# A change to a kernel

A Trainium2 kernel in raw Bass. Each change is traced through the code before it is run; then its result is given, and at the end why.

## The inputs

From the reference program:

~~~python
kernel_name = 'mk_audio_tower_d1_tok_audfeat256_r4_e3303e'
~~~

The reference program's inputs, by name, type and shape:

~~~text
x: float32 [32, 1, 10240]
L0_tok_conv0_w: float32 [128, 1, 10]
L0_tok_conv0_b: float32 [128]
L0_tok_conv1_w: float32 [128, 128, 8]
L0_tok_conv1_b: float32 [128]
L0_tok_conv2_w: float32 [128, 128, 4]
L0_tok_conv2_b: float32 [128]
L0_tok_conv3_w: float32 [128, 128, 4]
L0_tok_conv3_b: float32 [128]
L0_tok_n0_w: float32 [128]
L0_tok_n0_b: float32 [128]
L0_tok_n1_w: float32 [128]
L0_tok_n1_b: float32 [128]
L0_tok_n2_w: float32 [128]
L0_tok_n2_b: float32 [128]
L0_tok_n3_w: float32 [128]
L0_tok_n3_b: float32 [128]
L0_tok_n4_w: float32 [128]
L0_tok_n4_b: float32 [128]
L0_tok_mlp_w1: float32 [128, 512]
L0_tok_mlp_b1: float32 [512]
L0_tok_mlp_w2: float32 [512, 512]
L0_tok_mlp_b2: float32 [512]
L0_tok_mlp_w3: float32 [512, 1]
L0_tok_mlp_b3: float32 [1]
L0_attn_W_qkv: float32 [64, 192]
L0_attn_b_qkv: float32 [192]
L0_attn_W_out: float32 [64, 64]
L0_attn_b_out: float32 [64]
L0_ffn_route_id: int32 [64]
L0_ffn_Wi: float32 [128, 64]
L0_ffn_bi: float32 [128]
L0_ffn_Wr: float32 [2, 16, 128, 128]
L0_ffn_br: float32 [2, 16, 128]
L0_ffn_Ws: float32 [2, 1, 128, 128]
L0_ffn_bs: float32 [2, 1, 128]
L0_ffn_Wo: float32 [64, 128]
L0_ffn_bo: float32 [64]
~~~

## The kernel

This version passes the check below. Parts that the changes do not touch are left out, as marked.

~~~python
from contextlib import ExitStack
import numpy as np
import concourse.bass as bass
from concourse import mybir
F32 = mybir.dt.float32
F32R = mybir.dt.float32r
I32 = mybir.dt.int32
ALU = mybir.AluOpType
ACT = mybir.ActivationFunctionType
AX = mybir.AxisListType.X
B, L = 32, 10240
C = 128
GB = 4
NG = B // GB
T0, T1, T2, T3 = 2048, 512, 256, 128
PH = 8
NW = T0 // PH
TAPS0, STRIDE0, PAD0 = 10, 5, 3
KX = TAPS0 * PH
KQ = KX + PH
K0 = KQ + 1
N = 2 * NW
W1P = T1 // 2 + 2
W2P = T2 + 2
DM = 512
MC = DM // C
TN = T3 // 2
D = 64
TOPK = T3 // 2
RG = 2
NR = GB * RG
TOK = 64
E = 16
EPS, TEMP = 1e-5, 1e-5
NEG = -3.0e38
IDENT, TRI, SHIFT, MEANS, ONES = 0, 128, 256, 384, 512
RAMP = 640
PHASE = RAMP + TN + 1
SAME = PHASE + PH
HALF = SAME + KQ
ROWNO = HALF + 32
NCONST = ROWNO + 1
CEN = TAPS0 + 4
GAIN, OFFS = CEN, CEN + 5
MB1, MB2, MW3 = CEN + 10, CEN + 14, CEN + 18
BS, BI, B3 = CEN + 22, CEN + 24, CEN + 25
NVEC = CEN + 26
def at(group, per, k):
    i, off = group
    c = off * per + k
    return c if i is None else i * per + c
def build(nc, a):
    with ExitStack() as ctx:
        def sb(name, shape, dt=F32):
            return ctx.enter_context(nc.sbuf_tensor(name, shape, dt))
        def ps(name):
            return ctx.enter_context(nc.psum_tensor(name, [128, 512], F32))
        def sem(name):
            return ctx.enter_context(nc.semaphore(name))
# ... lines 60 to 79 left out
        ws = sb("ws", [128, 2, 128])
        brt = sb("brt", [E, 2, 128])
        brh, brl = sb("brh", [E, 2, 128], F32R), sb("brl", [E, 2, 128], F32R)
# ... lines 83 to 99 left out
        KINDS = (1, 2, 3, 4)
        WIDE = {1: 512, 2: 512, 3: 512, 4: GB * TN}
# ... lines 102 to 146 left out
        u = [ub[:, n, :] for n in range(3)]
        wr = sb("wr", [128, NR, 2, 128])
        res = sb("res", [128, GB, D])
        wc_raw = g2[:, :, :].rearrange("p m (t c) -> p (m t) c", c=128)
        m1raw = g1[0]
        m2raw = wr[:, :, :, :].rearrange("p (k n) l c -> p k (n l c)", k=MC)
        pF, pC = ps("pF"), [ps(f"pC{n}") for n in range(3)]
        pM = [ps("pM0"), ps("pM1")]
        pT = [ps("pT0"), ps("pT1")]
        var_bank = {1: pC, 2: [pC[2]], 3: [pM[0]], 4: [pM[1]]}
        s_const, s_wcload, s_small = sem("const_loaded"), sem("conv_weights_loaded"), sem("small_weights_loaded")
        s_mlpw, s_setup, s_dset = sem("mlp_weights_loaded"), sem("setup_pe"), sem("setup_dve")
        s_rows, s_ready = sem("ones_rows_set"), sem("buffers_set")
        s_w0l, s_wcc, s_wch, s_wcl = (sem(x) for x in ("w0_low", "conv_weights_centred", "conv_weights_high", "conv_weights_low"))
        s_rest = sem("later_weights_ready")
        s_x = [sem(f"x_loaded{k}") for k in range(2)]
        s_quad, s_quadx, s_var0, s_eps0 = sem("quad"), sem("quad_times_x"), sem("var0"), sem("eps0")
        s_rstd0, s_rst0w, s_rb0 = sem("rstd0"), sem("rstd0_spread"), sem("rstd0_on_rows")
        s_xs, s_xh, s_xl = sem("x_scaled"), sem("x_high"), sem("x_low")
        s_c0, s_h0h, s_h0l, s_pad0 = sem("conv0"), sem("h0_high"), sem("h0_low"), sem("h0_pads")
        s_c1, s_c2, s_c3 = sem("conv1"), sem("conv2"), sem("conv3")
        s_conv = {1: s_c1, 2: s_c2, 3: s_c3}
        s_pad1, s_pad2 = sem("h1_pads"), sem("h2_pads")
        ns = {n: {x: sem(f"n{n}_{x}") for x in ("y", "sq", "var", "eps", "rstd", "rb", "z", "act", "hi", "lo")}
              for n in KINDS}
        PER = {1: 4, 2: 2, 3: 1, 4: 1}
        s_ft, s_fsum, s_fmean, s_ftc = sem("fT"), sem("f_sum"), sem("f_mean"), sem("fT_centred")
        s_m1, s_g1, s_g1h, s_g1l = sem("mlp1"), sem("gelu1"), sem("gelu1_high"), sem("gelu1_low")
        s_m2, s_g2, s_g2sum, s_m3, s_exp3, s_sig = sem("mlp2"), sem("gelu2"), sem("gelu2_summed"), sem("mlp3"), sem("exp3"), sem("sigmoid")
        s_tot, s_impn, s_cum, s_over, s_wm = sem("total"), sem("imp_normed"), sem("cumsum"), sem("over"), sem("wmat_product")
        s_wmat, s_pool, s_hb = sem("wmat"), sem("pooled"), sem("h_plus_bout")
        s_ln, s_lr, s_lx, s_lxp, s_lxt = (sem(x) for x in ("ln_stats", "ln_rstd", "ln_x", "ln_xT_product", "ln_xT"))
        s_qkvp, s_q, s_v, s_sp, s_s = (sem(x) for x in ("qkv_product", "queries", "v", "score_product", "scores"))
        s_top, s_sm, s_e, s_etp, s_et = (sem(x) for x in ("topk", "masked", "exp", "expT_product", "expT"))
        s_op, s_ha = sem("attn_product"), sem("attn_added")
        s_hc = sem("ha_plus_bo")
        s_fp, s_u, s_res, s_out, s_wr = (sem(x) for x in ("ffn_product", "ffn_relu", "result", "stored", "experts_loaded"))
        s_chain = {x: sem(f"chain_{x}") for x in ("sigmoid", "total", "over", "ln1", "ln2", "mask", "den")}
        SMALL = [(wqkvt[:, :, :], a["wqkvt"]), (wout[:, :], a["wout"]), (bout[:, :], a["bout"]),
                 (wi[:, :], a["wi"]), (ws[:, :, :], a["ws"]), (brt[:, :, :], a["brt"]), (wo[:, :], a["wo"]),
                 (bo[:, :], a["bo"]), (route_i[:, :], a["route"])]
        CT1 = 8
        block = ctx.enter_context(nc.Block())
        def wait_apart(engine, semaphore, value):
            if not isinstance(value, int):
                value = engine.to_reg(value)
            engine.wait_ge(s_ready, 1)
            engine.wait_ge(semaphore, value)
        PRE, FIRST = (None, 0), (None, 1)
        LOOPS = NG - 3
        def nxt(group):
            return group[0], group[1] + 1
        @block.sync
        def _(sp):
            sp.dma_start(vec[:, :], a["vecs"]).then_inc(s_const, 16)
            sp.dma_start(cst[:, :], a["consts"]).then_inc(s_const, 16)
            sp.wait_ge(s_rows, 2)
            def load_x(group, k, first=False):
                i, off = group
                if not first:
                    sp.wait_ge(s_xs, at(group, 2, k + 1 - 2))
                n = off * 2 + k if i is None else i * 2 + (off * 2 + k)
                src = a["x"][n, :, :] if i is None else a["x"][bass.ds(n, 1), :, :].rearrange("a r n -> (a r) n")
                sp.dma_start(xt[k][0:KX, :], src).then_inc(s_x[k], 16)
            def load_experts(group):
                i, off = group
                for n in range(NR):
                    c = off * NR + n if i is None else i * NR + (off * NR + n)
                    src = pick[0:1, c:c + 1] if i is None else pick[0:1, bass.ds(c, 1)]
                    x = sp.value_load(src, min_val=0, max_val=E)
                    sp.dma_start(wr[:, n, :, :], a["wr"][bass.ds(x, 1), :, :, :].rearrange("e p l o -> (e p) l o"))\
                      .then_inc(s_wr, 16)
            def store(group):
                i, off = group
                sp.wait_ge(s_res, at(group, 1, 1))
                src = res[:, :, :]
                n = off * GB if i is None else i * GB + off * GB
                o = a["out"][bass.ds(n, GB), :, :] if i is not None else a["out"][n:n + GB, :, :]
                sp.dma_start(o.rearrange("b c n -> c b n"), src).then_inc(s_out, 16)
                sp.wait_ge(s_out, at(group, 16, 16))
            load_x(PRE, 0, True)
            sp.dma_start(wc_raw[:, :, :], a["wconv"]).then_inc(s_wcload, 16)
            load_x(PRE, 1, True)
            for dst, src in SMALL:
                sp.dma_start(dst, src).then_inc(s_small, 16)
            sp.dma_start(m1raw[:, :], a["m1"]).then_inc(s_mlpw, 16)
            sp.dma_start(m2raw[:, :, :], a["m2"]).then_inc(s_mlpw, 16)
            def body(gf, gb, gc, gd):
                if gf:
                    load_x(nxt(gf), 0)
                    load_x(nxt(gf), 1)
                if gd:
                    store(gd)
                if gc:
                    load_experts(gc)
            body(PRE, None, None, None)
            body(FIRST, PRE, None, None)
            sp.wait_ge(s_rest, 3)
            body((None, 2), FIRST, PRE, None)
            with sp.Fori(0, LOOPS) as i:
                body((i, 3), (i, 2), (i, 1), (i, 0))
            body(None, (None, NG - 1), (None, NG - 2), (None, NG - 3))
            body(None, None, (None, NG - 1), (None, NG - 2))
            body(None, None, None, (None, NG - 1))
            sp.wait_ge(s_x[1], 16 * (NG + 1))
            sp.wait_ge(s_out, 16 * NG)
        @block.tensor
        def _(pe):
            def mm(out, lhs, rhs, start=True, stop=True):
                return nc.tensor.matmul(out, lhs, rhs, start=start, stop=stop)
            pe.wait_ge(s_const, 32)
            mm(pM[0][:, 0:CEN], cst[:, MEANS:MEANS + 128], vec[:, 0:CEN]).then_inc(s_setup, 1)
            pe.wait_ge(s_dset, 3)
            mm(pF[0:KQ, 0:KQ], w0rep[:, :], w0rep[:, :]).then_inc(s_setup, 1)
            pe.wait_ge(s_dset, 4)
            nc.tensor.transpose(pC[0][0:K0, 0:128], w0gain[:, :], ident).then_inc(s_setup, 1)
            def fold_attention():
                pe.wait_ge(s_small, 16 * len(SMALL))
                mm(pT[0][0:D + 1, 0:D + 1], wqkvt[:, 0, :], wqkvt[:, 1, :])
                mm(pT[1][0:D + 1, 0:D], wqkvt[:, 2, :], wout[:, :]).then_inc(s_setup, 1)
            def quad_form(group, k):
                pe.wait_ge(s_x[k], at(group, 16, 16))
                if not (group is PRE and k == 0):
                    pe.wait_ge(s_xs, at(group, 2, k))
                mm(pF[0:KQ, :], gram[:, :], xt[k][:, :]).then_inc(s_quad, 1)
            def var0(group, k):
                pe.wait_ge(s_quadx, at(group, 2, k + 1))
                for b in range(4):
                    m = mm(pF[:, PH * b:PH * b + PH], quad[:, 128 * b:128 * b + 128],
                           cst[0:KQ, PHASE:PHASE + PH])
                m.then_inc(s_var0, 1)
            def spread0(group, k):
                pe.wait_ge(s_rst0w, at(group, 2, k + 1))
                for b in range(4):
                    m = mm(pF[0:KQ, 128 * b:128 * b + 128], rst0w[:, b, :], ident)
                m.then_inc(s_rb0, 1)
            def split3(out, wh, wl, xhi, xlo, first=True, last=True):
                mm(out, wh, xhi, first, False)
                mm(out, wh, xlo, False, False)
                return mm(out, wl, xhi, False, last)
# ... lines 287 to 322 left out
            def var(n, group, idx, buf=0, blocks=4):
                pe.wait_ge(ns[n]["sq"], at(group, PER[n], idx))
                for b in range(blocks):
                    m = mm(var_bank[n][buf][:, b:b + 1], sq[n][buf][:, 128 * b:128 * b + 128], cst[:, ONES:ONES + 1])
                m.then_inc(ns[n]["var"], 1)
            def spread(n, group, idx, bank, blocks=4):
                pe.wait_ge(ns[n]["rstd"], at(group, PER[n], idx))
                for b in range(blocks):
                    m = mm(bank[:, 128 * b:128 * b + 128], rstd[n][:, b:b + 1].to_broadcast([128, 128]), ident)
                m.then_inc(ns[n]["rb"], 1)
            def conv3(group, gc):
                pe.wait_ge(ns[2]["lo"], at(group, 2, 2))
                pe.wait_ge(s_pad2, at(group, 2, 2))
                if gc:
                    pe.wait_ge(ns[4]["z"], at(gc, 1, 1))
                for t in range(4):
                    m = split3(pM[0][:, :], wch[:, 12 + t, :], wcl[:, 12 + t, :], h2[:, 0, :, t:t + 2 * T3 - 1:2],
                               h2[:, 1, :, t:t + 2 * T3 - 1:2], t == 0, t == 3)
                m.then_inc(s_c3, 1)
            def f_transposes(group):
                pe.wait_ge(ns[3]["act"], at(group, 1, 1))
                for b in range(GB):
                    m = nc.tensor.transpose(pM[1][:, 128 * b:128 * b + 128], f[:, 128 * b:128 * b + 128], ident)
                m.then_inc(s_ft, 1)
            def mlp1(group, ms):
                pe.wait_ge(ns[3]["lo"], at(group, 1, 1))
                for m_ in ms:
                    if m_ == 1:
                        pe.wait_ge(s_ftc, at(group, 1, 1))
                    if m_ >= 2:
                        pe.wait_ge(s_g1, at(group, MC, m_ - 1))
                    w = slice(128 * m_, 128 * m_ + 128)
                    split3(pM[m_ % 2][:, :], m1h[:, w], m1l[:, w], fh[:, :], fl[:, :]).then_inc(s_m1, 1)
# ... lines 356 to 366 left out
            def mlp3(group):
                pe.wait_ge(s_g2sum, at(group, MC, MC))
                for b in range(GB):
                    m = mm(pM[0][:, b:b + 1], g2sum[:, 128 * b:128 * b + 128], cst[:, ONES:ONES + 1])
                m.then_inc(s_m3, 1)
            def total(group):
                pe.wait_ge(s_sig, at(group, 1, 1))
                mm(pM[1][:, 0:GB], cst[:, ONES:ONES + 128], imp[:, :]).then_inc(s_tot, 1)
            def cumsum(group):
                pe.wait_ge(s_impn, at(group, 1, 1))
                mm(pM[1][:, 0:GB], cst[:, TRI:TRI + 128], impn[:, :]).then_inc(s_cum, 1)
            def shares(group):
                pe.wait_ge(s_over, at(group, 1, 1))
                mm(pM[0][:, 0:GB * TN], cst[:, SHIFT:SHIFT + 128], diff[:, :, :]).then_inc(s_wm, 1)
            def pool(group):
                pe.wait_ge(s_wmat, at(group, 1, 1))
                for b in range(GB):
                    m = mm(pM[1][:, TN * b:TN * b + TN], ftc[:, b, :], wmat[:, b, :])
                m.then_inc(s_pool, 1)
            def x_transposes(group):
                wait_apart(pe, s_lx, at(group, 2, 1))
                for b in range(GB):
                    m = nc.tensor.transpose(pT[0][0:D, 128 * b:128 * b + 128], lx[:, b, :], ident)
                m.then_inc(s_lxp, 1)
            def qkv(group, gd):
                pe.wait_ge(s_lxt, at(group, 2, 1))
                if gd:
                    pe.wait_ge(s_res, at(gd, 1, 1))
                mm(pT[1][0:D + 1, :], wqk[:, :], lxt[:, :]).then_inc(s_qkvp, 1)
                for b in range(GB):
                    m = mm(pT[0][:, D * b:D * b + D], lxt[:, 128 * b:128 * b + 128], wvo[:, :])
                m.then_inc(s_qkvp, 1)
            def scores(group):
                pe.wait_ge(s_q, at(group, 1, 1))
                for b in range(GB):
                    w = slice(128 * b, 128 * b + 128)
                    m = mm(pT[1][:, w], qT[:, w], lxt[:, w])
                m.then_inc(s_sp, 1)
            def e_transposes(group):
                pe.wait_ge(s_e, at(group, 1, 1))
                for b in range(GB):
                    m = nc.tensor.transpose(pT[0][:, 128 * b:128 * b + 128], e[:, b, :], ident)
                m.then_inc(s_etp, 1)
            def attend(group):
                pe.wait_ge(s_et, at(group, 1, 1))
                for b in range(GB):
                    m = mm(pT[0][:, D * b:D * b + D], eT[:, b, :], v[:, b, :])
                m.then_inc(s_op, 1)
            def x2_transposes(group):
                wait_apart(pe, s_lx, at(group, 2, 2))
                for b in range(GB):
                    m = nc.tensor.transpose(pT[1][0:D, 128 * b:128 * b + 128], l2x[:, b, :], ident)
                m.then_inc(s_lxp, 1)
            def ffn_in(group):
                pe.wait_ge(s_lxt, at(group, 2, 2))
                mm(pT[0][:, :], wi[:, :], l2t[:, :]).then_inc(s_fp, 1)
            def ffn_layer(group, l):
                i, off = group
                pe.wait_ge(s_u, at(group, 3, l + 1))
                if l == 0:
                    pe.wait_ge(s_wr, at(group, 16 * NR, 16 * NR))
                p = pT[1 - l]
                mm(p[:, :], ws[:, l, :], u[l][:, :], True, False)
                hot = onehot[:, off * NR:off * NR + NR] if i is None else onehot[:, bass.ds(i * NR + off * NR, NR)]
                for n in range(NR):
                    w = slice(TOK * n, TOK * n + TOK)
                    nc.tensor.matmul(p[:, w], wr[:, n, l, :], u[l][:, w], start=False, stop=False,
                                     skip_group_check=True)
                hot = hot.unsqueeze(2).to_broadcast([E, NR, TOK])
                nc.tensor.matmul(p[:, :], brl[:, l, :], hot, start=False, stop=False)
                nc.tensor.matmul(p[:, :], brh[:, l, :], hot, start=False, stop=True).then_inc(s_fp, 1)
            def ffn_out(group):
                pe.wait_ge(s_u, at(group, 3, 3))
                for b in range(GB):
                    m = mm(pT[1][:, D * b:D * b + D], u[2][:, 128 * b:128 * b + 128], wo[:, :])
                m.then_inc(s_fp, 1)
            def body(gf, gb, gc, gd):
                ng = gf and nxt(gf)
                before = gb and ((1, at(gb, 4, 3)), (1, at(gb, 4, 4)), (2, at(gb, 2, 1)))
                if gf: conv0(gf, 0, (0,), before)
                if gf: conv0(gf, 0, (1, 2), before)
                if gf: quad_form(gf, 1)
                if gf is PRE: fold_attention()
                if gc: mlp3(gc)
                if gf: conv0(gf, 0, (3, 4, 5), None)
                if gc: total(gc)
# ... lines 453 to 516 left out
            body(PRE, None, None, None)
            pe.wait_ge(s_rest, 3)
            body(FIRST, PRE, None, None)
            body((None, 2), FIRST, PRE, None)
# ... lines 521 to 526 left out
        def _(sc):
            def do(out, in_, func, **k):
                return nc.scalar.activation(out, in_, func, **k)
            def x_high(group, k):
                sc.wait_ge(s_xs, at(group, 2, k + 1))
                do(xh[0:KQ, :], xs[0:KQ, :], ACT.Copy).then_inc(s_xh, 1)
            def relu0(group, k, js):
                for j in js:
                    sc.wait_ge(s_c0, at(group, 2 * PH, PH * k + j + 1))
                    do(h0[:, 0, j, :, 1:1 + NW], pC[j % 3][:, :].rearrange("p (b w) -> p b w", b=2), ACT.Relu)\
                        .then_inc(s_h0h, 1)
            def squares(n, group, idx, src, buf=0, cols=512):
                sc.wait_ge(s_pool if n == 4 else s_conv[n], at(group, PER[n], idx))
                nb = len(y[n])
                if n < 3 and not (group[0] is None and group[1] * PER[n] + idx <= nb):
                    sc.wait_ge(ns[n]["lo"], at(group, PER[n], idx - nb))
                bias = {} if n == 4 else {"bias": cen[:, TAPS0 + n:TAPS0 + n + 1]}
                do(y[n][buf][:, 0:cols], src, ACT.Identity, **bias).then_inc(ns[n]["y"], 1)
                do(sq[n][buf][:, 0:cols], src, ACT.Square, **bias).then_inc(ns[n]["sq"], 1)
            def relu(n, group, idx, cols=512):
                sc.wait_ge(ns[n]["z"], at(group, PER[n], idx))
                x = y[n][(idx - 1) % len(y[n])][:, 0:cols]
                do(x, x, ACT.Relu, bias=vec[:, OFFS + n:OFFS + n + 1],
                   scale=vec[:, GAIN + n:GAIN + n + 1]).then_inc(ns[n]["act"], 1)
            def gelu1(group, ms):
                for m in ms:
                    sc.wait_ge(s_m1, at(group, MC, m + 1))
                    if m >= 2:
                        sc.wait_ge(s_g1l, at(group, MC, m - 1))
                    do(g1[m % 2][:, :], pM[m % 2][:, :], ACT.Gelu, bias=vec[:, MB1 + m:MB1 + m + 1]).then_inc(s_g1, 1)
            def gelu2(group, ms):
                for m in ms:
                    sc.wait_ge(s_m2, at(group, MC, m + 1))
                    do(g2[:, m, :], pM[m % 2][:, :], ACT.Gelu, bias=vec[:, MB2 + m:MB2 + m + 1]).then_inc(s_g2, 1)
            def exp3(group):
                sc.wait_ge(s_m3, at(group, 1, 1))
                do(sig[:, 0, :], pM[0][:, 0:GB], ACT.Exp, bias=neg3[:, :], scale=-1.0).then_inc(s_exp3, 1)
            def x_rows(group, second):
                sc.wait_ge(s_lxp, at(group, 2, 1 + second))
                do((l2t if second else lxt)[0:D, :], pT[second][0:D, :], ACT.Copy).then_inc(s_lxt, 1)
            def q_rows(group):
                sc.wait_ge(s_qkvp, at(group, 2, 1))
                do(qT[:, :], pT[1][0:D + 1, :], ACT.Copy).then_inc(s_q, 1)
            def v_rows(group):
                sc.wait_ge(s_qkvp, at(group, 2, 2))
                do(v[:, :, :], pT[0][:, 0:GB * D].rearrange("p (b d) -> p b d", b=GB), ACT.Copy).then_inc(s_v, 1)
            def copy_scores(group):
                sc.wait_ge(s_sp, at(group, 1, 1))
                do(s[:, :, :], pT[1][:, :].rearrange("p (b d) -> p b d", b=GB), ACT.Copy, scale=float(D) ** -0.5)\
                    .then_inc(s_s, 1)
            def exps(group):
                sc.wait_ge(s_sm, at(group, 1, 1))
                for b in range(GB):
                    x = do(e[:, b, :], s[:, b, :], ACT.Exp, bias=nmax[:, b:b + 1], accum_out=den[:, b:b + 1])
                x.then_inc(s_e, 1)
            def e_rows(group):
                sc.wait_ge(s_etp, at(group, 1, 1))
                do(eT[:, :, :], pT[0][:, :].rearrange("p (b d) -> p b d", b=GB), ACT.Copy).then_inc(s_et, 1)
            def ffn_relu(group, l):
                sc.wait_ge(s_fp, at(group, 4, l + 1))
                b = vec[:, BI:BI + 1] if l == 0 else vec[:, BS + l - 1:BS + l]
                do(u[l][:, :], pT[l % 2][:, :], ACT.Relu, bias=b).then_inc(s_u, 1)
            def body(gf, gb, gc, gd):
                ng = gf and nxt(gf)
                if gf: relu0(gf, 0, (0, 1, 2))
                if gb: relu(1, gb, 4)
                if gc: exp3(gc)
                if gf: relu0(gf, 0, (3, 4, 5))
                if gd: e_rows(gd)
                if gf: relu0(gf, 0, (6, 7))
                if gb: squares(2, gb, 2, pC[2][:, :])
                if gd: x_rows(gd, 1)
                if gf: squares(1, gf, 1, pC[0][:, :], 0)
                if gc: squares(4, gc, 1, pM[1][:, 0:GB * TN], cols=GB * TN)
                if gf: x_high(gf, 1)
                if gb: relu(2, gb, 2)
                if gd: ffn_relu(gd, 0)
                if gc: relu(4, gc, 1, GB * TN)
                if gf: squares(1, gf, 2, pC[1][:, :], 1)
                if gf: relu(1, gf, 1)
                if gd: ffn_relu(gd, 1)
                if gb: squares(3, gb, 1, pM[0][:, :])
                if gd: ffn_relu(gd, 2)
                if gf: relu(1, gf, 2)
                if gf: relu0(gf, 1, (0, 1, 2))
                if gc: x_rows(gc, 0)
                if gb: relu(3, gb, 1)
                if gf: relu0(gf, 1, (3, 4, 5))
                if gc: q_rows(gc)
                if gc: v_rows(gc)
                if gf: relu0(gf, 1, (6, 7))
                if gc: copy_scores(gc)
                if gf: squares(2, gf, 1, pC[2][:, :])
                if gb: gelu1(gb, range(MC))
                if gf: squares(1, gf, 3, pC[0][:, :], 0)
                if gf: x_high(ng, 0)
                if gb: gelu2(gb, (0,))
                if gf: relu(2, gf, 1)
                if gb: gelu2(gb, (1,))
                if gf: squares(1, gf, 4, pC[1][:, :], 1)
                if gf: relu(1, gf, 3)
                if gb: gelu2(gb, (2, 3))
                if gc: exps(gc)
            def conv_high(n):
                sc.wait_ge(s_wcc, n + 1)
                t = slice(CT1 * n, CT1 * n + CT1)
                do(wch[:, t, :], wc_raw[:, t, :], ACT.Copy).then_inc(s_wch, 1)
# ... lines 634 to 647 left out
        def _(ve):
            V = nc.vector
            count = [0]
            def step(ins):
                count[0] += 1
                ins.then_inc(s_dset, 1)
                ve.wait_ge(s_dset, count[0])
            def split(hi, lo, x):
                step(V.tensor_copy(hi, x))
                step(V.tensor_tensor(lo, x, hi.bitcast(F32), ALU.subtract))
# ... lines 658 to 668 left out
            step(V.tensor_tensor(w0h[:, :, :], w0th[:, :].bitcast(F32).unsqueeze(1).to_broadcast([K0, PH, 128]),
                                 cst[0:K0, PHASE:PHASE + PH].unsqueeze(2).to_broadcast([K0, PH, 128]), ALU.mult))
            def conv_means(n):
                ve.wait_ge(s_wcload, 16)
                t = slice(CT1 * n, CT1 * n + CT1)
                step(V.tensor_reduce(wc_mean[:, t], wc_raw[:, t, :], AX, ALU.add))
                step(V.tensor_scalar(wc_mean[:, t], wc_mean[:, t], 1.0 / C, None, ALU.mult))
            def conv_centre(n):
                t = slice(CT1 * n, CT1 * n + CT1)
                V.tensor_tensor(wc_raw[:, t, :], wc_raw[:, t, :],
                                wc_mean[:, t].unsqueeze(2).to_broadcast([128, CT1, 128]), ALU.subtract)\
                    .then_inc(s_wcc, 1)
            def later_small():
                step(V.tensor_scalar(neg3[:, :], vec[:, B3:B3 + 1], -1.0, None, ALU.mult))
                ve.wait_ge(s_setup, 4)
                step(V.tensor_copy(wqk[:, :], pT[0][0:D + 1, 0:D + 1]))
                step(V.tensor_copy(wvo[:, :], pT[1][0:D + 1, 0:D]))
                step(V.tensor_copy(route_f[:, :], route_i[:, :]))
                step(V.tensor_scalar(onehot[:, :], route_f[:, :], cst[0:E, ROWNO:ROWNO + 1], None, ALU.is_equal))
                step(V.tensor_scalar(route_in[:, :], route_f[0:1, :], 0.0, None, ALU.is_ge))
                step(V.tensor_scalar(route_c[:, :], route_f[0:1, :], float(E), None, ALU.is_lt))
                step(V.tensor_tensor(route_in[:, :], route_in[:, :], route_c[:, :], ALU.mult))
                step(V.tensor_scalar(route_c[:, :], route_f[0:1, :], 0.0, float(E), ALU.max, ALU.min))
                step(V.tensor_scalar(route_c[:, :], route_c[:, :], -float(E), None, ALU.add))
                step(V.tensor_tensor(route_c[:, :], route_c[:, :], route_in[:, :], ALU.mult))
                step(V.tensor_scalar(pick[:, :], route_c[:, :], float(E), None, ALU.add))
                for l in range(2):
                    step(V.tensor_tensor(ws[:, l, :], ws[:, l, :], ident, ALU.add))
                split(brh[:, :, :], brl[:, :, :], brt[:, :, :])
                V.memset(lv[:, :], 1.0).then_inc(s_rest, 1)
            def later_mlp():
                ve.wait_ge(s_mlpw, 32)
                for hi, lo, raw in ((m1h[:, :], m1l[:, :], m1raw[:, :]), (m2h[:, :, :], m2l[:, :, :], m2raw[:, :, :])):
                    step(V.tensor_copy(hi, raw))
                    V.tensor_tensor(lo, raw, hi.bitcast(F32), ALU.subtract).then_inc(s_rest, 1)
            def quad_x(group, k):
                ve.wait_ge(s_quad, at(group, 2, k + 1))
                V.tensor_tensor(quad[:, :], pF[0:KQ, :], xt[k][:, :], ALU.mult).then_inc(s_quadx, 1)
            def eps_0(group, k):
                ve.wait_ge(s_var0, at(group, 2, k + 1))
                V.tensor_scalar(eps0[:, :], pF[:, 0:32], 1.0 / (C - 1), EPS, ALU.mult, ALU.add)\
                    .then_inc(s_eps0, 1)
                root0(group, k)
            STEPS = 10
            def root0(group, k):
                n = [k * STEPS]
                def link(ins):
                    n[0] += 1
                    ins.then_inc(s_rstd0, 1)
                    ve.wait_ge(s_rstd0, at(group, 2 * STEPS, n[0]))
                ve.wait_ge(s_eps0, at(group, 2, k + 1))
                link(V.tensor_scalar(rstd0[:, :].bitcast(I32), eps0[:, :].bitcast(I32), -0.5, float(0x5f3759df),
                                     ALU.mult, ALU.add))
                for _ in range(3):
                    link(V.tensor_tensor(newt[:, :], rstd0[:, :], rstd0[:, :], ALU.mult))
                    link(V.scalar_tensor_tensor(out=newt[:, :], in0=newt[:, :], scalar=-0.5, in1=eps0[:, :],
                                                op0=ALU.mult, op1=ALU.mult))
                    link(V.scalar_tensor_tensor(out=rstd0[:, :], in0=newt[:, :], scalar=1.5, in1=rstd0[:, :],
                                                op0=ALU.add, op1=ALU.mult))
            def spread_0(group, k):
                V.tensor_copy(rst0w[:, :, :].rearrange("p b (t j) -> p b t j", j=PH),
                              rstd0[:, :].rearrange("p (b j) -> p b j", j=PH).unsqueeze(2)
                              .to_broadcast([128, 4, TAPS0 + 1, PH])).then_inc(s_rst0w, 1)
            def scale_x(group, k):
                ve.wait_ge(s_rb0, at(group, 2, k + 1))
                V.tensor_tensor(xs[0:KQ, :], xt[k][:, :], pF[0:KQ, :], ALU.mult).then_inc(s_xs, 1)
            def low0(group, k, js):
                for j in js:
                    ve.wait_ge(s_h0h, at(group, 2 * PH, PH * k + j + 1))
                    V.scalar_tensor_tensor(out=h0[:, 1, j, :, 1:1 + NW],
                                           in0=pC[j % 3][:, :].rearrange("p (b w) -> p b w", b=2), scalar=0.0,
                                           in1=h0[:, 0, j, :, 1:1 + NW].bitcast(F32), op0=ALU.max,
                                           op1=ALU.subtract).then_inc(s_h0l, 1)
            def eps(n, group, idx, buf=0, blocks=4):
                ve.wait_ge(ns[n]["var"], at(group, PER[n], idx))
                V.tensor_scalar(vare[n][:, 0:blocks], var_bank[n][buf][:, 0:blocks], 1.0 / (C - 1), EPS, ALU.mult, ALU.add)\
                    .then_inc(ns[n]["eps"], 1)
            def norm(n, group, idx, bank, buf=0, cols=512):
                ve.wait_ge(ns[n]["rb"], at(group, PER[n], idx))
                V.tensor_tensor(y[n][buf][:, 0:cols], y[n][buf][:, 0:cols], bank[:, 0:cols], ALU.mult)\
                    .then_inc(ns[n]["z"], 1)
            def centre_f(group):
                ve.wait_ge(s_ft, at(group, 1, 1))
                p = pM[1][:, :].rearrange("p (b c) -> p b c", b=GB)
                V.tensor_reduce(fsum[:, :], p, AX, ALU.add).then_inc(s_fsum, 1)
                ve.wait_ge(s_fsum, at(group, 1, 1))
                V.tensor_scalar(fmean[:, :], fsum[:, :], 1.0 / C, None, ALU.mult).then_inc(s_fmean, 1)
                ve.wait_ge(s_fmean, at(group, 1, 1))
                V.tensor_tensor(ftc[:, :, :], p, fmean[:, :].unsqueeze(2).to_broadcast([128, GB, 128]),
                                ALU.subtract).then_inc(s_ftc, 1)
            def low1(group, ms):
                for m in ms:
                    ve.wait_ge(s_g1h, at(group, MC, m + 1))
                    V.tensor_tensor(g1l[:, m, :], g1[m % 2][:, :], g1h[:, m, :].bitcast(F32), ALU.subtract)\
                        .then_inc(s_g1l, 1)
            def sum_g2(group, ms):
                for m in ms:
# ... lines 766 to 769 left out
                    else:
                        ve.wait_ge(s_g2sum, at(group, MC, m))
                        V.scalar_tensor_tensor(out=g2sum[:, :], in0=g2[:, m, :], scalar=w, in1=g2sum[:, :],
                                               op0=ALU.mult, op1=ALU.add).then_inc(s_g2sum, 1)
            def chain(s_done, per):
                k = [0]
                def link(group, ins, wait=True):
                    k[0] += 1
                    ins.then_inc(s_done, 1)
                    if wait:
                        ve.wait_ge(s_done, at(group, per, k[0]))
                return link
            def sigmoid(group):
                ve.wait_ge(s_exp3, at(group, 1, 1))
                link = chain(s_chain["sigmoid"], 2)
                link(group, V.tensor_scalar(sig[:, 1, :], sig[:, 0, :], 1.0, None, ALU.add))
                link(group, V.reciprocal(sig[:, 2, :], sig[:, 1, :]))
                V.tensor_scalar(imp[:, :], sig[:, 2, :], TEMP, None, ALU.add).then_inc(s_sig, 1)
            def normalise(group):
                ve.wait_ge(s_tot, at(group, 1, 1))
                link = chain(s_chain["total"], 1)
                link(group, V.reciprocal(rtot[:, :], pM[1][:, 0:GB]))
                V.scalar_tensor_tensor(out=impn[:, :], in0=imp[:, :], scalar=float(TN), in1=rtot[:, :],
                                       op0=ALU.mult, op1=ALU.mult).then_inc(s_impn, 1)
            def overs(group):
                ve.wait_ge(s_cum, at(group, 1, 1))
                link = chain(s_chain["over"], 1 + GB)
                link(group, V.tensor_copy(cums[:, :], pM[1][:, 0:GB]))
                for b in range(GB):
                    link(group, V.tensor_scalar(over[:, b, :], cst[:, RAMP:RAMP + TN + 1], cums[:, b:b + 1], 0.0,
                                                ALU.add, ALU.max), b == GB - 1)
                V.tensor_tensor(diff[:, :, :], over[:, :, 0:TN], over[:, :, 1:TN + 1], ALU.subtract)\
                    .then_inc(s_over, 1)
            def copy_shares(group):
                ve.wait_ge(s_wm, at(group, 1, 1))
                V.tensor_copy(wmat[:, :, :], pM[0][:, 0:GB * TN].rearrange("p (b n) -> p b n", b=GB))\
                    .then_inc(s_wmat, 1)
            def ln_stats(group, src, which):
                link = chain(s_chain[f"ln{which}"], 2 * GB)
                for b in range(GB):
                    link(group, V.bn_stats(bn[:, b, :], src[:, b, :]), False)
                wait_apart(ve, s_chain[f"ln{which}"], at(group, 2 * GB, GB))
                for b in range(GB):
                    link(group, V.bn_aggr(mv[:, b, :], bn[:, b, :]), b == GB - 1)
                V.tensor_scalar(lv[:, :], mv[:, :, 1], EPS, None, ALU.add).then_inc(s_ln, 1)
            def ln_apply(group, src, dst, which):
                ve.wait_ge(s_lr, at(group, 2, which))
                for b in range(GB):
                    x = V.tensor_scalar(dst[:, b, :], src[:, b, :], mv[:, b, 0:1], lr[:, b:b + 1],
                                        ALU.subtract, ALU.mult)
                x.then_inc(s_lx, 1)
            h_rows = h[:, 0:GB * D].rearrange("p (b n) -> p b n", b=GB)
            def ln1_stats(group):
                ve.wait_ge(ns[4]["act"], at(group, 1, 1))
                ln_stats(group, h_rows, 1)
            def ln2_stats(group):
                ve.wait_ge(s_ha, at(group, 1, 1))
                ln_stats(group, ha[:, :, :], 2)
            NTOP = TOPK // 8
            def topk(group, rounds):
                for r in rounds:
                    if r == 0:
                        wait_apart(ve, s_s, at(group, 1, 1))
                    src = s if r == 0 else swork
                    for b in range(GB):
                        if r:
                            wait_apart(ve, s_top, at(group, TOPS, (2 * r - 1) * GB + b + 1))
                        V.max(top[:, b, :], src[:, b, :]).then_inc(s_top, 1)
                    if r < NTOP - 1:
                        for b in range(GB):
                            wait_apart(ve, s_top, at(group, TOPS, 2 * r * GB + b + 1))
                            V.match_replace(swork[:, b, :], top[:, b, :], src[:, b, :], NEG).then_inc(s_top, 1)
            TOPS = (2 * NTOP - 1) * GB
            def mask(group):
                ve.wait_ge(s_top, at(group, TOPS, TOPS))
                link = chain(s_chain["mask"], GB + 1)
                for b in range(GB):
                    link(group, V.scalar_tensor_tensor(out=s[:, b, :], in0=s[:, b, :], scalar=top[:, b, 7:8],
                                                       in1=s[:, b, :], op0=ALU.is_ge, op1=ALU.mult), b == GB - 1)
                link(group, V.tensor_reduce(smax[:, :], s[:, :, :], AX, ALU.max))
                V.tensor_scalar(nmax[:, :], smax[:, :], -1.0, None, ALU.mult).then_inc(s_sm, 1)
            def add_attn(group):
                ve.wait_ge(s_e, at(group, 1, 1))
                link = chain(s_chain["den"], 1)
                link(group, V.reciprocal(rden[:, :], den[:, :]), False)
                ve.wait_ge(s_hb, at(group, 1, 1))
                ve.wait_ge(s_op, at(group, 1, 1))
                ve.wait_ge(s_chain["den"], at(group, 1, 1))
                for b in range(GB):
                    x = V.scalar_tensor_tensor(out=ha[:, b, :], in0=pT[0][:, D * b:D * b + D], scalar=rden[:, b:b + 1],
                                               in1=hb[:, b, :], op0=ALU.mult, op1=ALU.add)
                x.then_inc(s_ha, 1)
            def result(group):
                ve.wait_ge(s_hc, at(group, 1, 1))
                ve.wait_ge(s_fp, at(group, 4, 4))
                V.tensor_tensor(res[:, :, :], pT[1][:, 0:GB * D].rearrange("p (b d) -> p b d", b=GB), hc[:, :, :],
                                ALU.add).then_inc(s_res, 1)
            def body(gf, gb, gc, gd):
                ng = gf and nxt(gf)
                if gf: low0(gf, 0, (0, 1, 2))
                if gf: quad_x(gf, 1)
                if gc: sigmoid(gc)
                if gf: low0(gf, 0, (3, 4, 5))
                if gc: normalise(gc)
                if gf: low0(gf, 0, (6, 7))
                if gc: overs(gc)
                if gd: add_attn(gd)
                if gd: ln2_stats(gd)
                if gf: eps_0(gf, 1)
                if gd: ln_apply(gd, ha, l2x, 2)
                if gc: copy_shares(gc)
                if gf: spread_0(gf, 1)
                if gb: eps(2, gb, 2)
                if gf is PRE: later_small()
                if gf: scale_x(gf, 1)
                if gb: norm(2, gb, 2, pC[2])
                if gc: eps(4, gc, 1, blocks=2)
                if gf: eps(1, gf, 1, 0)
                if gc: norm(4, gc, 1, pM[0], cols=GB * TN)
                if gf: norm(1, gf, 1, pC[0], 0)
                if gc: ln1_stats(gc)
                if gc: ln_apply(gc, h_rows, lx, 1)
                if gf: eps(1, gf, 2, 1)
                if gf: norm(1, gf, 2, pC[1], 1)
                if gb: eps(3, gb, 1)
                if gd: result(gd)
                if gf: low0(gf, 1, (0, 1, 2))
                if gf: quad_x(ng, 0)
                if gb: norm(3, gb, 1, pM[0])
                if gf: low0(gf, 1, (3, 4, 5))
                if gb: centre_f(gb)
                if gf: low0(gf, 1, (6, 7))
                if gf: eps_0(ng, 0)
                if gf: spread_0(ng, 0)
                if gf is PRE: later_mlp()
                if gc: topk(gc, range(0, 2))
                if gb: low1(gb, range(MC))
                if gc: topk(gc, range(2, 4))
                if gf: eps(2, gf, 1)
                if gf: scale_x(ng, 0)
                if gb: sum_g2(gb, (0,))
                if gc: topk(gc, range(4, 5))
                if gf: norm(2, gf, 1, pC[2])
                if gb: sum_g2(gb, (1,))
                if gf: eps(1, gf, 3, 0)
                if gc: topk(gc, range(5, 7))
                if gf: norm(1, gf, 3, pC[0], 0)
                if gf: eps(1, gf, 4, 1)
                if gc: topk(gc, range(7, 8))
                if gc: mask(gc)
                if gb: sum_g2(gb, (2,))
                if gf: norm(1, gf, 4, pC[1], 1)
                if gb: sum_g2(gb, (3,))
# ... lines 923 to 931 left out
            body(PRE, None, None, None)
            body(FIRST, PRE, None, None)
            body((None, 2), FIRST, PRE, None)
            with ve.Fori(0, LOOPS) as i:
                body((i, 3), (i, 2), (i, 1), (i, 0))
# ... lines 937 to 940 left out
        def _(po):
            G = nc.gpsimd
            def root(out, in_):
                return G.tensor_tensor(out, in_, cst[:, HALF:HALF + in_.shape[1]], ALU.pow)
            def keep(out, in_):
                return G.tensor_scalar(out, in_, 1.0, 0.0, ALU.mult, ALU.add)
            def x_low(group, k):
                po.wait_ge(s_xh, at(group, 2, k + 1))
                G.tensor_tensor(xl[0:KQ, :], xs[0:KQ, :], xh[0:KQ, :].bitcast(F32), ALU.subtract).then_inc(s_xl, 1)
            def rootn(n, group, idx, blocks=4):
                po.wait_ge(ns[n]["eps"], at(group, PER[n], idx))
                root(rstd[n][:, 0:blocks], vare[n][:, 0:blocks]).then_inc(ns[n]["rstd"], 1)
            def pads0(group, k):
                wait_apart(po, s_h0l, at(group, 2 * PH, PH * k + PH))
                for dj, dw, sj, sw in ((6, 0, 2, 1), (7, 0, 1, 1), (0, NW + 1, 6, NW), (1, NW + 1, 5, NW)):
                    x = keep(h0[:, :, dj, :, dw:dw + 1], h0[:, :, sj, :, sw:sw + 1].bitcast(F32))
                x.then_inc(s_pad0, 1)
            def splitn(n, group, idx, hi, lo, src):
                wait_apart(po, ns[n]["act"], at(group, PER[n], idx))
                keep(hi, src).then_inc(ns[n]["hi"], 1)
                po.wait_ge(ns[n]["hi"], at(group, PER[n], idx))
                G.tensor_tensor(lo, src, hi.bitcast(F32), ALU.subtract).then_inc(ns[n]["lo"], 1)
            def split1(group, k, r):
                splitn(1, group, 2 * k + r + 1, h1[:, 0, r, :, 1:1 + T2], h1[:, 1, r, :, 1:1 + T2],
                       y[1][r][:, :].rearrange("p (b w) -> p b w", b=2))
            def pads1(group, k):
                wait_apart(po, ns[1]["lo"], at(group, 4, 2 * k + 2))
                for dr, dw, sr, sw in ((1, 0, 1, 1), (0, T2 + 1, 0, T2)):
                    x = keep(h1[:, :, dr, :, dw:dw + 1], h1[:, :, sr, :, sw:sw + 1].bitcast(F32))
                x.then_inc(s_pad1, 1)
            def split2(group, k):
                b = slice(2 * k, 2 * k + 2)
                splitn(2, group, k + 1, h2[:, 0, b, 1:1 + T2], h2[:, 1, b, 1:1 + T2],
                       y[2][0][:, :].rearrange("p (b w) -> p b w", b=2))
                wait_apart(po, ns[2]["lo"], at(group, 2, k + 1))
                for dw, sw in ((0, 2), (T2 + 1, T2 - 1)):
                    x = keep(h2[:, :, b, dw:dw + 1], h2[:, :, b, sw:sw + 1].bitcast(F32))
                x.then_inc(s_pad2, 1)
            def split3(group):
                splitn(3, group, 1, fh[:, :], fl[:, :], f[:, :])
            def high1(group, ms):
                for m in ms:
                    wait_apart(po, s_g1, at(group, MC, m + 1))
                    keep(g1h[:, m, :], g1[m % 2][:, :]).then_inc(s_g1h, 1)
            def add_bout(group, gd):
                po.wait_ge(ns[4]["act"], at(group, 1, 1))
                if gd:
                    po.wait_ge(s_ha, at(gd, 1, 1))
                G.tensor_tensor(hb[:, :, :], h[:, 0:GB * D].rearrange("p (b n) -> p b n", b=GB),
                                bout[:, :].unsqueeze(1).to_broadcast([128, GB, D]), ALU.add).then_inc(s_hb, 1)
            def add_bo(group):
                po.wait_ge(s_ha, at(group, 1, 1))
                G.tensor_tensor(hc[:, :, :], ha[:, :, :], bo[:, :].unsqueeze(1).to_broadcast([128, GB, D]),
                                ALU.add).then_inc(s_hc, 1)
            def ln_root(group, which):
                po.wait_ge(s_ln, at(group, 2, which))
                root(lr[:, :], lv[:, :]).then_inc(s_lr, 1)
            def body(gf, gb, gc, gd):
                ng = gf and nxt(gf)
                if gf: pads0(gf, 0)
                if gd: ln_root(gd, 2)
                if gb: rootn(2, gb, 2)
                if gf: x_low(gf, 1)
                if gb: split2(gb, 1)
                if gc: rootn(4, gc, 1, 2)
                if gf: rootn(1, gf, 1)
                if gd: add_bo(gd)
                if gc: ln_root(gc, 1)
                if gc: add_bout(gc, gd)
                if gf: split1(gf, 0, 0)
                if gf: rootn(1, gf, 2)
                if gf: split1(gf, 0, 1)
                if gf: pads1(gf, 0)
                if gb: rootn(3, gb, 1)
                if gb: split3(gb)
                if gf: pads0(gf, 1)
                if gb: high1(gb, range(MC))
                if gf: rootn(2, gf, 1)
                if gf: x_low(ng, 0)
                if gf: split2(gf, 0)
                if gf: rootn(1, gf, 3)
                if gf: rootn(1, gf, 4)
                if gf: split1(gf, 1, 0)
                if gf: split1(gf, 1, 1)
                if gf: pads1(gf, 1)
# ... lines 1026 to 1037 left out
            def conv_low(n):
                po.wait_ge(s_wch, n + 1)
                t = slice(CT1 * n, CT1 * n + CT1)
                G.tensor_tensor(wcl[:, t, :], wc_raw[:, t, :], wch[:, t, :].bitcast(F32), ALU.subtract)\
                    .then_inc(s_wcl, 1)
# ... lines 1043 to 1073 left out
def kernel(**inputs):
    import concourse.bacc as bacc
    from concourse.bass_utils import run_bass_kernel_spmd
    p = {k.replace("L0_", ""): np.asarray(x) for k, x in inputs.items()}
    x = np.pad(p["x"][:, 0, :], ((0, 0), (PAD0, PAD0)), mode="reflect")
    at_ = (STRIDE0 * PH * np.arange(NW)[None, None, :] + STRIDE0 * np.arange(PH)[None, :, None]
           + np.arange(TAPS0)[:, None, None])
    win = x[:, at_].reshape(B // 2, 2, KX, NW).transpose(0, 2, 1, 3).reshape(B // 2, KX, N)
    win = np.pad(win, ((0, 2), (0, 0), (0, 0)))
    col = lambda v: v.reshape(-1, 128).T
    vecs = np.concatenate(
        [p["tok_conv0_w"][:, 0, :]] + [p[f"tok_conv{n}_b"][:, None] for n in range(4)]
        + [p[f"tok_n{n}_w"][:, None] for n in range(5)] + [p[f"tok_n{n}_b"][:, None] for n in range(5)]
        + [col(p["tok_mlp_b1"]), col(p["tok_mlp_b2"]), col(p["tok_mlp_w3"]), col(p["ffn_bs"][0, 0]),
           col(p["ffn_bs"][1, 0]), col(p["ffn_bi"]), np.broadcast_to(p["tok_mlp_b3"][None, :], (128, 1))], axis=1)
    wconv = np.concatenate([p[f"tok_conv{n}_w"].transpose(1, 2, 0) for n in (1, 2, 3)], axis=1)
    arrays = {
        "consts": shape_constants(),
        "vecs": vecs,
        "wconv": wconv,
        "m1": p["tok_mlp_w1"],
        "m2": p["tok_mlp_w2"].reshape(MC, 128, DM).transpose(1, 0, 2),
        "wqkvt": np.concatenate([p["attn_W_qkv"], p["attn_b_qkv"][None, :]]).T.reshape(3, D, D + 1).transpose(1, 0, 2),
        "wout": p["attn_W_out"],
        "bout": np.broadcast_to(p["attn_b_out"][None, :], (128, D)),
        "wi": p["ffn_Wi"].T,
        "ws": p["ffn_Ws"][:, 0].transpose(2, 0, 1),
        "brt": p["ffn_br"].transpose(1, 0, 2),
        "wo": p["ffn_Wo"].T,
        "bo": np.broadcast_to(p["ffn_bo"][None, :], (128, D)),
        "route": np.broadcast_to(p["ffn_route_id"][None, :], (E, B * RG)),
        "wr": np.pad(p["ffn_Wr"].transpose(1, 3, 0, 2), ((0, 1), (0, 0), (0, 0), (0, 0))),
        "x": win,
    }
    arrays = {k: np.ascontiguousarray(v) for k, v in arrays.items()}
    nc = bacc.Bacc("TRN2", target_bir_lowering=False, num_devices=1)
    a = {k: nc.dram_tensor(f"in_{k}", v.shape, mybir.dt.from_np(v.dtype), kind="ExternalInput").ap()
         for k, v in arrays.items()}
    a["out"] = nc.dram_tensor("out", (B, C, TN), F32, kind="ExternalOutput").ap()
    build(nc, a)
    r = run_bass_kernel_spmd(nc, [{f"in_{k}": v for k, v in arrays.items()}], core_ids=[0])
    return r.results[0]["out"]
~~~

## The check

Each version is built for the chip and then run in the instruction-level simulator with its race detector on. The run must end, and the outputs must be finite and agree with the reference within bounds. A version can fail by a data race, a semaphore race, a deadlock, NaN or inf, wrong values, a read of memory that it has not written, or a refusal by the build. The simulator fills memory that was never written with NaN and refuses most reads of bytes that still belong to an earlier tile.

## Change 1, to the kernel above

~~~diff
--- before.py
+++ after.py
@@ -159,6 +159,7 @@
         s_rows, s_ready = sem("ones_rows_set"), sem("buffers_set")
         s_w0l, s_wcc, s_wch, s_wcl = (sem(x) for x in ("w0_low", "conv_weights_centred", "conv_weights_high", "conv_weights_low"))
         s_rest = sem("later_weights_ready")
+        s_raw, s_sum, s_kept = sem("raw_experts_loaded"), sem("shared_added"), sem("summed_experts_stored")
         s_x = [sem(f"x_loaded{k}") for k in range(2)]
         s_quad, s_quadx, s_var0, s_eps0 = sem("quad"), sem("quad_times_x"), sem("var0"), sem("eps0")
         s_rstd0, s_rst0w, s_rb0 = sem("rstd0"), sem("rstd0_spread"), sem("rstd0_on_rows")
@@ -214,7 +215,7 @@
                     c = off * NR + n if i is None else i * NR + (off * NR + n)
                     src = pick[0:1, c:c + 1] if i is None else pick[0:1, bass.ds(c, 1)]
                     x = sp.value_load(src, min_val=0, max_val=E)
-                    sp.dma_start(wr[:, n, :, :], a["wr"][bass.ds(x, 1), :, :, :].rearrange("e p l o -> (e p) l o"))\
+                    sp.dma_start(wr[:, n, :, :], a["sums"][bass.ds(x, 1), :, :, :].rearrange("e p l o -> (e p) l o"))\
                       .then_inc(s_wr, 16)
             def store(group):
                 i, off = group
@@ -240,8 +241,22 @@
                 if gc:
                     load_experts(gc)
             body(PRE, None, None, None)
+            sp.wait_ge(s_rest, 3)
+            def move(n, load):
+                half = a["wr" if load else "sums"][NR * n:NR * n + NR, :, :, :].rearrange("e p l o -> p e l o")
+                if load:
+                    sp.dma_start(wr[:, :, :, :], half).then_inc(s_raw, 16)
+                else:
+                    sp.wait_ge(s_sum, n + 1)
+                    sp.dma_start(half, wr[:, :, :, :]).then_inc(s_kept, 16)
+            move(0, True)
+            move(0, False)
+            sp.wait_ge(s_kept, 16)
+            move(1, True)
             body(FIRST, PRE, None, None)
-            sp.wait_ge(s_rest, 3)
+            move(1, False)
+            sp.dma_start(a["sums"][E, :, :, :], ws[:, :, :]).then_inc(s_kept, 16)
+            sp.wait_ge(s_kept, 16 * 3)
             body((None, 2), FIRST, PRE, None)
             with sp.Fori(0, LOOPS) as i:
                 body((i, 3), (i, 2), (i, 1), (i, 0))
@@ -422,19 +437,18 @@
                 mm(pT[0][:, :], wi[:, :], l2t[:, :]).then_inc(s_fp, 1)
             def ffn_layer(group, l):
                 i, off = group
-                pe.wait_ge(s_u, at(group, 3, l + 1))
                 if l == 0:
                     pe.wait_ge(s_wr, at(group, 16 * NR, 16 * NR))
+                wait_apart(pe, s_u, at(group, 3, l + 1))
                 p = pT[1 - l]
-                mm(p[:, :], ws[:, l, :], u[l][:, :], True, False)
                 hot = onehot[:, off * NR:off * NR + NR] if i is None else onehot[:, bass.ds(i * NR + off * NR, NR)]
+                hot = hot.unsqueeze(2).to_broadcast([E, NR, TOK])
+                mm(p[:, :], brl[:, l, :], hot, True, False)
                 for n in range(NR):
                     w = slice(TOK * n, TOK * n + TOK)
                     nc.tensor.matmul(p[:, w], wr[:, n, l, :], u[l][:, w], start=False, stop=False,
                                      skip_group_check=True)
-                hot = hot.unsqueeze(2).to_broadcast([E, NR, TOK])
-                nc.tensor.matmul(p[:, :], brl[:, l, :], hot, start=False, stop=False)
-                nc.tensor.matmul(p[:, :], brh[:, l, :], hot, start=False, stop=True).then_inc(s_fp, 1)
+                mm(p[:, :], brh[:, l, :], hot, False, True).then_inc(s_fp, 1)
             def ffn_out(group):
                 pe.wait_ge(s_u, at(group, 3, 3))
                 for b in range(GB):
@@ -701,6 +715,11 @@
                 for hi, lo, raw in ((m1h[:, :], m1l[:, :], m1raw[:, :]), (m2h[:, :, :], m2l[:, :, :], m2raw[:, :, :])):
                     step(V.tensor_copy(hi, raw))
                     V.tensor_tensor(lo, raw, hi.bitcast(F32), ALU.subtract).then_inc(s_rest, 1)
+            def add_shared(n):
+                ve.wait_ge(s_raw, 16 * n + 16)
+                w = wr[:, :, :, :].rearrange("p n l o -> p n (l o)")
+                V.tensor_tensor(w, w, ws[:, :, :].rearrange("p l o -> p (l o)").unsqueeze(1).to_broadcast([128, NR, 256]),
+                                ALU.add).then_inc(s_sum, 1)
             def quad_x(group, k):
                 ve.wait_ge(s_quad, at(group, 2, k + 1))
                 V.tensor_tensor(quad[:, :], pF[0:KQ, :], xt[k][:, :], ALU.mult).then_inc(s_quadx, 1)
@@ -881,6 +900,7 @@
                 if gf: spread_0(gf, 1)
                 if gb: eps(2, gb, 2)
                 if gf is PRE: later_small()
+                if gf is FIRST: add_shared(0)
                 if gf: scale_x(gf, 1)
                 if gb: norm(2, gb, 2, pC[2])
                 if gc: eps(4, gc, 1, blocks=2)
@@ -902,6 +922,7 @@
                 if gf: eps_0(ng, 0)
                 if gf: spread_0(ng, 0)
                 if gf is PRE: later_mlp()
+                if gf is FIRST: add_shared(1)
                 if gc: topk(gc, range(0, 2))
                 if gb: low1(gb, range(MC))
                 if gc: topk(gc, range(2, 4))
@@ -1102,13 +1123,14 @@
         "wo": p["ffn_Wo"].T,
         "bo": np.broadcast_to(p["ffn_bo"][None, :], (128, D)),
         "route": np.broadcast_to(p["ffn_route_id"][None, :], (E, B * RG)),
-        "wr": np.pad(p["ffn_Wr"].transpose(1, 3, 0, 2), ((0, 1), (0, 0), (0, 0), (0, 0))),
+        "wr": p["ffn_Wr"].transpose(1, 3, 0, 2),
         "x": win,
     }
     arrays = {k: np.ascontiguousarray(v) for k, v in arrays.items()}
     nc = bacc.Bacc("TRN2", target_bir_lowering=False, num_devices=1)
     a = {k: nc.dram_tensor(f"in_{k}", v.shape, mybir.dt.from_np(v.dtype), kind="ExternalInput").ap()
          for k, v in arrays.items()}
+    a["sums"] = nc.dram_tensor("sums", (E + 1, 128, 2, 128), F32).ap()
     a["out"] = nc.dram_tensor("out", (B, C, TN), F32, kind="ExternalOutput").ap()
     build(nc, a)
     r = run_bass_kernel_spmd(nc, [{f"in_{k}": v for k, v in arrays.items()}], core_ids=[0])
~~~

### Trace

**Step 1. The hunks.**
- Three semaphores are added: `s_raw`, `s_sum`, `s_kept`.
- `load_experts` now reads `a["sums"]` in DRAM instead of `a["wr"]`.
- On SP, `wait_ge(s_rest, 3)` moves ahead of `body(FIRST, ...)`. `move(n, load)` is added, which carries halves of 8 experts between DRAM and SBUF `wr`, along with a store of `ws` into row `E` of `sums` and waits on `s_kept`.
- `ffn_layer`: the `ws` matmul is gone. `brl` opens the group in `pT[1-l]`, and the `s_u` wait becomes `wait_apart`.
- `add_shared(n)` on VectorE adds `ws` into `wr`. It is called twice in `body(FIRST, ...)`.
- Host: `wr` loses its padded row, and `sums` of (17,128,2,128) F32 is created.

**Step 2. Do the values add up?** Before, layer l gave `ws[l]ᵀu + wr[e,l]ᵀu + bias`, with `ws` already holding the identity from `later_small`. Now `wr` holds `raw + ws`, so one matmul per row gives the same sum. The result differs only by fp32 rounding. An invalid route has `pick` = 16. Its row used to be zero, leaving `ws` alone; now row 16 is `ws` itself. `onehot` is zero there, as before. The `ws` term covers all 512 columns through 8 slices of 64, `TOK * n` from 0 to 448. The values agree.

**Step 3. Shapes and coverage of `sums`.** `move(0)` uses rows 0:8 and `move(1)` rows 8:16; row 16 comes from `ws[:, :, :]`, shape [128,2,128], equal to `a["sums"][E]`. All 17 rows are written, and `value_load(max_val=E)` reaches at most 16. The source `e p l o -> p e l o` is [128,8,2,128], as is `wr`. In DRAM the walk is p step 256, e step 32768, then a run of 256 elements. That is 1024 runs of 1 KiB with 128 partitions outermost, far below the descriptor limit. The raw `wr` input has exactly 16 rows, all inside the slices.

**Step 4. Does the first load overwrite `m2raw`, which aliases `wr`?** The last reader is the second `tensor_tensor(lo, raw, ...)` in `later_mlp`, which carries the third `s_rest` increment. SP waits `s_rest` 3 before `move(0, True)`. The `m2` DMA itself was waited for by VectorE with `s_mlpw` 32. This also puts `pick` and the final `ws` before every later SP access. It closes.

**Step 5. The round trip, with numbers.** `move(0, True)`: `s_raw` 16. `add_shared(0)` waits 16 and gives `s_sum` 1. `move(0, False)` waits 1 and gives `s_kept` 16. SP waits 16 before `move(1, True)`, so the store has finished reading `wr`. Only then does `s_raw` climb to 32, and `add_shared(1)` waits 32, giving `s_sum` 2. `move(1, False)` waits 2, and the `ws` store follows. Those two are in flight together on `s_kept`. Can a partial count mislead? The Trainium skill's DMA page warns of two DMAs sharing one semaphore, where a wait for less than the total can pass early. Here the wait is `16 * 3`, the full total, so nothing partial can meet it. Both stores have landed before `load_experts` reads `sums` or writes `wr`.

**Step 6. Can the earlier `s_rest` wait deadlock?** SP `body(PRE)` issues the group 1 loads, waiting `s_xs` 1 and 2. VectorE reaches `later_mlp` after `quad_x(FIRST,0)` and `eps_0(FIRST,0)`, which need only the first of those loads. It does not need group 2, so `s_rest` 3 arrives.

**Step 7. Can `s_sum` 1 deadlock?** SP has not issued group 2's x loads when it waits. `add_shared(0)` stands before `scale_x(FIRST,1)` on VectorE. The PE body is partly left out, but `quad_form` for group 2, k=0, must wait `s_xs` at 4, and that fourth increment is `scale_x(FIRST,1)` itself. In the passing version nothing VectorE needs before `scale_x(FIRST,1)` could therefore sit behind that quad form. No cycle.

**Step 8. Can `s_sum` 2 deadlock?** `add_shared(1)` follows `quad_x(ng,0)`, which needs x of group 2, k=0. SP issues that in `body(FIRST, ...)` before `move(1, False)`; its waits are `s_xs` 3 and 4. The fourth comes after `add_shared(0)` and before `add_shared(1)`. Group 3's loads come after `s_kept` 48, and their quad form needs `s_xs` 6 from the next VectorE body. The first `store` and first expert use come later still. It terminates.

**Step 9. `add_shared` as an instruction.** Output and `in0` are the same pattern [128,8,256], so each element is read at the address it writes. `in1` is `ws` with step 0 over 8. Both SBUF inputs start at partition 0, the same quadrant, so the Trainium skill's hang condition on the VectorE page is not met. All are F32. The neighbours, `later_small`'s absence in FIRST, `scale_x` and `topk`, touch other buffers. `ws` was completed by `step` waits.

**Step 10. The PSUM group in `ffn_layer`.** `mm(p, brl, hot, True, False)` covers all 128 partitions and 512 columns, K=16. It clears the bits over the bank and sets them, so the eight slices and `brh` accumulate. Mixing F32R bias matmuls with F32 ones in this group existed before; only the order changed. `brl` as the opener has the same shapes as before.
Is the bank free? For l=0, `pT[1]` was read by `x_rows(…,1)`, waited for by `ffn_in` through `s_lxt`. For l=1, `pT[0]` was read by `ffn_relu(0)`, whose `s_u` was passed for l=0. The `s_u` wait still precedes the opener and every read of `u`.

**Step 11. `wait_apart` and `s_wr`.** It waits `s_ready` 1, set during start-up, then `s_u`. Putting `s_wr` first changes no dependency: both are needed before the matmuls, and SP's expert loads do not wait on `s_u` of the same group. Later overwrites of `wr` follow `store(gd)`, which waits `s_res`, hence after that group's ffn.

**Step 12. Removed waits and resources.** No wait was tied only to the PE read of `ws`. Counting the printed names gives 126 semaphores, now 129, below the 256 on the core, of which some are reserved. SBUF does not grow. `dram_tensor` without `kind` makes a scratch tensor; the Trainium skill does not say what the builder defaults to, and nothing printed contradicts it.

**Step 13. Weighing.** No fault was found. The riskiest new access is the reuse of `wr` as staging, between `move(1, False)` and `load_experts(PRE)`; `sp.wait_ge(s_kept, 16 * 3)` closes it. What remains is the unseen part of the bodies and the default kind of `sums`. The forecast is a pass.

Verdict before the run: it passes the check (chance of passing: 88 in 100).

### Result

The version passed the check.

## Why change 1 passed

A near version deadlocked:

~~~text
DeadlockException: Deadlock detected!
simulate(): machine quiescent with 36 timeline(s) still parked — deadlock:
  core 0 I-1054: parked on SemWait { wait: SyncWait { sync_type: semaphore, id: 141, ant_name: Some("n1_rstd"), wait_mode: sem_ge_imm, wait_value: Some(5), wait_reg: None }, receive_overhead_ns: 29 }
  core 0 I-2741: parked on SemWait { wait: SyncWait { sync_type: semaphore, id: 125, ant_name: Some("x_scaled"), wait_mode: sem_ge_imm, wait_value: Some(4), wait_reg: None }, receive_overhead_ns: 8 }
[cut]
~~~

From that version to this one:

~~~diff
--- before.py
+++ after.py
@@ -242,15 +242,18 @@
                     load_experts(gc)
             body(PRE, None, None, None)
+            sp.wait_ge(s_rest, 3)
+            def move(n, load):
+                half = a["wr" if load else "sums"][NR * n:NR * n + NR, :, :, :].rearrange("e p l o -> p e l o")
+                if load:
+                    sp.dma_start(wr[:, :, :, :], half).then_inc(s_raw, 16)
+                else:
+                    sp.wait_ge(s_sum, n + 1)
+                    sp.dma_start(half, wr[:, :, :, :]).then_inc(s_kept, 16)
+            move(0, True)
+            move(0, False)
+            sp.wait_ge(s_kept, 16)
+            move(1, True)
             body(FIRST, PRE, None, None)
-            sp.wait_ge(s_rest, 3)
-            for n in range(2):
-                if n:
-                    sp.wait_ge(s_kept, 16)
-                half = wr[:, :, :, :]
-                sp.dma_start(half, a["wr"][NR * n:NR * n + NR, :, :, :].rearrange("e p l o -> p e l o"))\
-                  .then_inc(s_raw, 16)
-                sp.wait_ge(s_sum, n + 1)
-                sp.dma_start(a["sums"][NR * n:NR * n + NR, :, :, :].rearrange("e p l o -> p e l o"), half)\
-                  .then_inc(s_kept, 16)
+            move(1, False)
             sp.dma_start(a["sums"][E, :, :, :], ws[:, :, :]).then_inc(s_kept, 16)
             sp.wait_ge(s_kept, 16 * 3)
~~~

The change could most easily have broken in the hand-over between SP and VectorE during `body(FIRST, ...)`. `add_shared(0)` waits for `s_raw` 16 and stands before `scale_x(gf, 1)`, the fourth `s_xs` increment. (The first comes in left-out lines and is inferred from the numbering.) SP's `body(FIRST, PRE, None, None)` waits for `s_xs` 3 and 4 in `load_x` for group 2. The raw load must therefore be issued before that body, and here `move(0, True)` is.

The near version issued it after the body. SP needed `s_xs` 4 first, VectorE needed `s_raw` first, and neither could move. The message shows `x_scaled` at 4. SP's `load_x` and ScalarE's `x_high(FIRST, 1)` both wait for that value, so which one I-2741 is remains open. `n1_rstd` at 5 is likely PE's `spread(1, FIRST, 1)`, further down the same stall.

The second half divides the other way. `add_shared(1)` follows `quad_x(ng, 0)`, which needs group 2's x, so `move(1, False)`, with its wait for `s_sum` 2, stands after the body. `sp.wait_ge(s_kept, 16)` protects `wr` before its refill, and `16 * 3` covers every store before experts are read.

The deciding rule comes from the code: a queue parked on a wait issues nothing behind it.

On a chip. No chip run of this version is shown, and a pass in the simulator leaves that open.

The trace in hindsight. The forecast was right. Steps 7 and 8 decided it: they place `add_shared(0)` before the fourth `s_xs` increment and `add_shared(1)` after the need for group 2's x. Step 9 is false in "The neighbours, ... `scale_x` and `topk`": in `body(FIRST, PRE, None, None)` `gc` is None, so no `topk` is emitted; `add_shared(1)` stands between `spread_0(ng, 0)` and `low1(gb, range(MC))`, which also touch other buffers. Step 12's 126 and 129 recount correctly. Step 7 reasons around the partly left-out PE body from the passing version's order; step 11 takes the setting of `s_ready` from left-out lines. The pass settles for the simulator step 13's doubts about the unseen bodies and the default kind of `sums`.

To carry over. When a load that another engine will wait for is added to an in-order queue, compare the waits in front of it with the increments that stand behind the consumer's wait, and do so for each half of a round trip.
